# A change to a kernel

A Trainium2 kernel in Tile. Each change is traced through the code before it is run; then its result is given, and at the end why.

## The reference

~~~python
import numpy as np
import jax
import jax.numpy as jnp
def _softmax(x, axis=-1):
    return jax.nn.softmax(x, axis=axis)
def _gelu(x):
    return jax.nn.gelu(x, approximate=True)
def _silu(x):
    return jax.nn.silu(x)
def _sigmoid(x):
    return jax.nn.sigmoid(x)
def _layernorm(x, axis=-1, eps=1e-05):
    m = jnp.mean(x, axis=axis, keepdims=True)
    v = jnp.var(x, axis=axis, keepdims=True)
    return (x - m) / jnp.sqrt(v + eps)
def _scatter_add(tgt, idx, src, axis=0):
    return tgt.at[idx].add(src)
def _segment_sum(src, seg, n):
    return jax.ops.segment_sum(src, seg, n)
kernel_name = 'mk_seq_preln_d1_jaxref_r4_f66671'
def setup_inputs(seed: int=0):
    np.random.seed(seed)
    _w = jnp.asarray
    def _L0_attn_setup():
        import jax, jax.numpy as jnp
        import numpy as np
        import math
        N_HEAD = 16
        N_EMBD = 256
        HEAD_D = N_EMBD // N_HEAD
        BASE = 2500
        def rope(Y):
            d = Y.shape[-1]
            t = Y.shape[-2]
            theta = BASE ** (-2.0 * jnp.arange(d // 2, dtype=Y.dtype) / d)
            theta2 = jnp.concatenate([theta, theta], axis=0)
            pos = jnp.arange(1, t + 1, dtype=Y.dtype)
            C = pos[:, None] * theta2[None, :]
            cos, sin = (jnp.cos(C), jnp.sin(C))
            Y2 = jnp.concatenate([-Y[..., d // 2:], Y[..., :d // 2]], axis=-1)
            return Y * cos + Y2 * sin
        key = jax.random.key(seed)
        ks = jax.random.split(key, 9)
        s = 0.02
        x = jax.random.normal(ks[0], (4, 512, N_EMBD), dtype=jnp.float32)
        Wq = jax.random.normal(ks[1], (N_EMBD, N_EMBD), dtype=jnp.float32) * s
        bq = jnp.zeros((N_EMBD,), dtype=jnp.float32)
        Wk = jax.random.normal(ks[2], (N_EMBD, N_EMBD), dtype=jnp.float32) * s
        bk = jnp.zeros((N_EMBD,), dtype=jnp.float32)
        Wv = jax.random.normal(ks[3], (N_EMBD, N_EMBD), dtype=jnp.float32) * s
        bv = jnp.zeros((N_EMBD,), dtype=jnp.float32)
        Wo = jax.random.normal(ks[4], (N_EMBD, N_EMBD), dtype=jnp.float32) * s
        bo = jnp.zeros((N_EMBD,), dtype=jnp.float32)
        return {'x': x, 'Wq': Wq, 'bq': bq, 'Wk': Wk, 'bk': bk, 'Wv': Wv, 'bv': bv, 'Wo': Wo, 'bo': bo}
    _L0_attn_in = _L0_attn_setup()
    def _L0_ffn_setup():
        import jax, jax.numpy as jnp
        import numpy as np
        BLOCK = 16
        _GRID = jnp.array([0.0, 0.5, 1.0, 1.5, 2.0, 3.0, 4.0, 6.0], dtype=jnp.float32)
        _MID = jnp.array([0.25, 0.75, 1.25, 1.75, 2.5, 3.5, 5.0], dtype=jnp.float32)
        def fp4_quant_dequant(x):
            shape = x.shape
            xb = x.reshape(shape[:-1] + (shape[-1] // BLOCK, BLOCK))
            scale = jnp.max(jnp.abs(xb), axis=-1, keepdims=True) / 6.0
            scale = jnp.maximum(scale, jnp.float32(1e-12))
            xn = xb / scale
            idx = jnp.searchsorted(_MID, jnp.abs(xn))
            q = _GRID[idx] * jnp.sign(xn) * scale
            return q.reshape(shape)
        def fp4_linear(x, w):
            xq = fp4_quant_dequant(x)
            wq = fp4_quant_dequant(w)
            return jnp.einsum('bsk,nk->bsn', xq, wq)
        key = jax.random.key(seed)
        k1, k2, k3, k4 = jax.random.split(key, 4)
        H, I = (256, 704)
        x = jax.random.normal(k1, (4, 1024, H), dtype=jnp.float32)
        w_gate = jax.random.normal(k2, (I, H), dtype=jnp.float32) * 0.02
        w_up = jax.random.normal(k3, (I, H), dtype=jnp.float32) * 0.02
        w_down = jax.random.normal(k4, (H, I), dtype=jnp.float32) * 0.02
        return {'x': x, 'w_gate': w_gate, 'w_up': w_up, 'w_down': w_down}
    _L0_ffn_in = _L0_ffn_setup()
    _d = {'L0_attn_x': _L0_attn_in['x'], 'L0_attn_Wq': _L0_attn_in['Wq'], 'L0_attn_bq': _L0_attn_in['bq'], 'L0_attn_Wk': _L0_attn_in['Wk'], 'L0_attn_bk': _L0_attn_in['bk'], 'L0_attn_Wv': _L0_attn_in['Wv'], 'L0_attn_bv': _L0_attn_in['bv'], 'L0_attn_Wo': _L0_attn_in['Wo'], 'L0_attn_bo': _L0_attn_in['bo'], 'L0_ffn_w_gate': _L0_ffn_in['w_gate'], 'L0_ffn_w_up': _L0_ffn_in['w_up'], 'L0_ffn_w_down': _L0_ffn_in['w_down']}
    _x0 = _d['L0_attn_x']
    _d['L0_attn_x'] = jax.random.normal(jax.random.fold_in(jax.random.key(seed), 1), (2, 2048, 256), dtype=_x0.dtype)
    del _x0
    return _d
def reference(L0_attn_x, L0_attn_Wq, L0_attn_bq, L0_attn_Wk, L0_attn_bk, L0_attn_Wv, L0_attn_bv, L0_attn_Wo, L0_attn_bo, L0_ffn_w_gate, L0_ffn_w_up, L0_ffn_w_down):
    def _L0_attn_ref(x, Wq, bq, Wk, bk, Wv, bv, Wo, bo):
        import jax, jax.numpy as jnp
        import numpy as np
        import math
        N_HEAD = 16
        N_EMBD = 256
        HEAD_D = N_EMBD // N_HEAD
        BASE = 2500
        def rope(Y):
            d = Y.shape[-1]
            t = Y.shape[-2]
            theta = BASE ** (-2.0 * jnp.arange(d // 2, dtype=Y.dtype) / d)
            theta2 = jnp.concatenate([theta, theta], axis=0)
            pos = jnp.arange(1, t + 1, dtype=Y.dtype)
            C = pos[:, None] * theta2[None, :]
            cos, sin = (jnp.cos(C), jnp.sin(C))
            Y2 = jnp.concatenate([-Y[..., d // 2:], Y[..., :d // 2]], axis=-1)
            return Y * cos + Y2 * sin
        b, t, _ = x.shape
        def split_heads(y):
            return y.reshape(b, t, N_HEAD, HEAD_D).transpose(0, 2, 1, 3)
        q = split_heads(x @ Wq.T + bq)
        k = split_heads(x @ Wk.T + bk)
        v = split_heads(x @ Wv.T + bv)
        q, k = (rope(q), rope(k))
        scale = math.sqrt(HEAD_D)
        att = jnp.einsum('bhqd,bhkd->bhqk', q, k) / scale
        mask = jnp.tril(jnp.ones((t, t), dtype=bool))
        att = jnp.where(mask, att, -jnp.inf)
        att = jax.nn.softmax(att, axis=-1)
        y = jnp.einsum('bhqk,bhkd->bhqd', att, v)
        y = y.transpose(0, 2, 1, 3).reshape(b, t, N_EMBD)
        return y @ Wo.T + bo
    def _L0_ffn_ref(x, w_gate, w_up, w_down):
        import jax, jax.numpy as jnp
        import numpy as np
        BLOCK = 16
        _GRID = jnp.array([0.0, 0.5, 1.0, 1.5, 2.0, 3.0, 4.0, 6.0], dtype=jnp.float32)
        _MID = jnp.array([0.25, 0.75, 1.25, 1.75, 2.5, 3.5, 5.0], dtype=jnp.float32)
        def fp4_quant_dequant(x):
            shape = x.shape
            xb = x.reshape(shape[:-1] + (shape[-1] // BLOCK, BLOCK))
            scale = jnp.max(jnp.abs(xb), axis=-1, keepdims=True) / 6.0
            scale = jnp.maximum(scale, jnp.float32(1e-12))
            xn = xb / scale
            idx = jnp.searchsorted(_MID, jnp.abs(xn))
            q = _GRID[idx] * jnp.sign(xn) * scale
            return q.reshape(shape)
        def fp4_linear(x, w):
            xq = fp4_quant_dequant(x)
            wq = fp4_quant_dequant(w)
            return jnp.einsum('bsk,nk->bsn', xq, wq)
        gate = fp4_linear(x, w_gate)
        y = fp4_linear(x, w_up)
        h = jax.nn.silu(gate) * y
        return fp4_linear(h, w_down)
    x = L0_attn_x
    x = x + _L0_attn_ref(_layernorm(x, axis=-1), L0_attn_Wq, L0_attn_bq, L0_attn_Wk, L0_attn_bk, L0_attn_Wv, L0_attn_bv, L0_attn_Wo, L0_attn_bo)
    x = x + _L0_ffn_ref(_layernorm(x, axis=-1), L0_ffn_w_gate, L0_ffn_w_up, L0_ffn_w_down)
    return x
_drawn_inputs = setup_inputs
def setup_inputs(seed=0):
    import zlib
    import numpy as np
    out = dict(_drawn_inputs(seed))
    spreads = {'L0_attn_bq': (0.0, 0.8),
     'L0_attn_bk': (0.0, 0.8),
     'L0_attn_bv': (0.0, 0.3),
     'L0_attn_bo': (0.0, 0.1)}
    factors = {'L0_attn_Wq': 8.0, 'L0_attn_Wk': 8.0, 'L0_attn_Wv': 8.0}
    for name, (base, spread) in spreads.items():
        noise = np.random.default_rng([zlib.crc32(name.encode()), seed]).standard_normal(out[name].shape)
        drawn = base * np.exp(spread * noise) if base else spread * noise
        out[name] = jnp.asarray(drawn.astype(out[name].dtype))
    for name, factor in factors.items():
        out[name] = (out[name] * factor).astype(out[name].dtype)
    return out
~~~

## The kernel

This version passes the check below. Parts that the changes do not touch are left out, as marked.

~~~python
from contextlib import ExitStack
import concourse.bass as bass
import concourse.tile as tile
from concourse import mybir
from concourse._compat import with_exitstack
from concourse.masks import make_identity
F32 = mybir.dt.float32
F32R = mybir.dt.float32r
BF16 = mybir.dt.bfloat16
I32 = mybir.dt.int32
AF = mybir.ActivationFunctionType
ALU = mybir.AluOpType
AX = mybir.AxisListType
PSUM = bass.MemoryType.PSUM
P = 128
N_HEAD = 16
HD = 16
SLOT = 32
STRIP = 64
GROUP = 4
NG = N_HEAD // GROUP
NDUO = N_HEAD // 2
AUG = HD + 1
ROPE_BASE = 2500
LN_EPS = 1e-5
NEG = -1.0e30
CH = 512
TPC = CH // P
BLOCK = 16
ORDERED = (
# ... lines 31 to 35 left out
MAGIC = 1.5 * 2.0**22
EXPONENT = 0x7F800000
NUDGE = 1.0 - 1.5 * 2.0**-23
def merged(*lists):
    lists = [x for x in lists if x]
    done = [0] * len(lists)
    out = []
    while any(d < len(x) for d, x in zip(done, lists)):
        i = min(
            (i for i in range(len(lists)) if done[i] < len(lists[i])),
            key=lambda i: (done[i] + 0.5) / len(lists[i]),
        )
        out.append(lists[i][done[i]])
        done[i] += 1
    return out
# ... lines 51 to 68 left out
):
    nc = tc.nc
    B, T, E = x.shape
    I = w_gate.shape[0]
    NT = T // P
    NC = T // CH
    KE = E // P
    KI = -(-I // P)
    IH = I // 2
    NBLK = E // P
    DUOS = NDUO // NBLK
    HEADS = N_HEAD // NBLK
    const = ctx.enter_context(tc.tile_pool(name="const", bufs=1))
    qry = ctx.enter_context(tc.tile_pool(name="qry", bufs=5))
    spill = ctx.enter_context(
        tc.tile_pool(name="spill", bufs=4, space=bass.MemoryType.DRAM)
    )
    att = ctx.enter_context(tc.tile_pool(name="att", bufs=2))
    exps = ctx.enter_context(tc.tile_pool(name="exps", bufs=4))
    pre = ctx.enter_context(tc.tile_pool(name="pre", bufs=1))
    ffn = ctx.enter_context(tc.tile_pool(name="ffn", bufs=2))
    ps_s = ctx.enter_context(tc.tile_pool(name="ps_s", bufs=3, space=PSUM))
    ps_a = ctx.enter_context(tc.tile_pool(name="ps_a", bufs=1, space=PSUM))
    ps_m = ctx.enter_context(tc.tile_pool(name="ps_m", bufs=1, space=PSUM))
    ident = const.tile([P, P], F32, name="ident")
    make_identity(nc, ident)
    def triangle(name, sign):
        full = pre.tile([P, 2, P], F32, tag="xnT", name="tri")
        nc.gpsimd.memset(full, 0.0)
        for strip in range(2):
            part = full[strip * STRIP : (strip + 1) * STRIP]
            nc.gpsimd.affine_select(
                out=part,
                in_=part,
                compare_op=ALU.is_ge,
                fill=NEG,
                base=0,
                pattern=[[-sign * STRIP, 2], [sign, P]],
                channel_multiplier=-sign,
            )
        t = const.tile([P, 2, P], BF16, name=name)
        nc.vector.tensor_copy(t, full)
        return t
    mask_q = triangle("mask_q", 1)
    mask_k = triangle("mask_k", -1)
    pick = const.tile([P, STRIP], BF16, name="pick")
    for strip in range(2):
        rows = slice(strip * STRIP, (strip + 1) * STRIP)
        nc.vector.tensor_copy(pick[rows], ident[rows, rows])
    less = []
    for d in range(2):
        flat = pre.tile([P, P], F32, tag="cs", name="flat")
        nc.gpsimd.memset(flat, 0.0)
        for h in range(2):
            r = STRIP * h + SLOT * d
            nc.gpsimd.memset(flat[r : r + SLOT], -1.0)
        t = const.tile([P, P], F32R, name=f"less{d}")
        nc.vector.tensor_copy(t, flat)
        less.append(t)
    minus_half = const.tile([P, 1], F32, name="minus_half")
    nc.gpsimd.memset(minus_half, -0.5)
    mslots = const.tile([P, TPC, GROUP, SLOT], F32, name="mslots")
    nc.gpsimd.memset(mslots, 0.0)
    bqk = const.tile([P, 2, 2, NBLK], F32, name="bqk")
    brows = pre.tile([4 * NBLK, P], F32, tag="xn", name="brows", bufs=3)
    for i, vec in enumerate((bq, bk)):
        plain = vec.rearrange("(n o) -> n o", n=NBLK)
        nc.scalar.dma_start(brows[i * NBLK : (i + 1) * NBLK], plain)
        rows = brows[(2 + i) * NBLK : (3 + i) * NBLK]
        for s in range(2):
            nc.scalar.dma_start(
                rows.rearrange("n (h s e) -> n h s e", s=2, e=HD // 2)[:, :, s],
                plain.rearrange("n (h s e) -> n h s e", s=2, e=HD // 2)[:, :, 1 - s],
            )
    bvb = const.tile([P, E], F32, name="bvb")
    bob = const.tile([P, E], F32, name="bob")
# ... lines 145 to 147 left out
    for c in range(NC):
        for blk in range(NBLK):
            kTs[c, blk] = const.tile([P, DUOS, CH], F32R, name=f"kT{c}_{blk}")
            v = const.tile([P, TPC * HEADS * AUG + HD], F32, name=f"v{c}_{blk}")
            vs[c, blk] = v
    wqkT = const.tile([P, KE, 2, 2, E], F32, name="wqkT")
    wvT = const.tile([P, KE, E], F32, name="wvT")
    woT = const.tile([P, KE, E], F32, name="woT")
    wgT = const.tile([P, KE, I], F32, name="wgT")
    wuT = const.tile([P, KE, I], F32, name="wuT")
    wdT = const.tile([P, KI, E], F32, name="wdT")
    def small(cols, name):
        return ps_m.tile([P, CH], F32, tag="pm", name=name)[:, :cols]
    last = {}
    seen = 0
    def in_order():
# ... lines 164 to 170 left out
        for ins in reversed(new):
            if ins.engine not in ORDERED:
                continue
            if ins.engine in last:
                tc.add_manual_dep(
                    ins,
                    last[ins.engine],
                    mybir.DependencyInfo(
                        mybir.DependencyClass.NoSync, mybir.DependencyReason.DATA
                    ),
                    reason="order of tracing",
                )
            last[ins.engine] = ins.name
        seen = len(made)
    def deviation(pool, src):
        stats = pool.tile([P, 6], F32, tag="stats", name="stats")
        mv = pool.tile([P, 2], F32, tag="mv", name="mv")
        ve = pool.tile([P, 1], F32, tag="ve", name="ve")
        rstd = pool.tile([P, 1], F32, tag="rstd", name="rstd")
        nc.vector.bn_stats(stats, src)
        nc.vector.bn_aggr(mv, stats)
        nc.gpsimd.tensor_scalar(ve, mv[:, 1:2], LN_EPS, 1.0, ALU.add, ALU.mult)
        nc.gpsimd.tensor_tensor(rstd, ve, minus_half, ALU.pow)
        return mv, rstd
    def normed(dst, src, mv, rstd):
        nc.vector.tensor_scalar(dst, src, mv[:, 0:1], rstd, ALU.subtract, ALU.mult)
    def fp4(src, engine=nc.gpsimd, step_of=None):
        r, n = src.shape
        nb = n // BLOCK
        def blocks(t):
            return t.rearrange("p (n k) -> p n k", k=BLOCK)
        def spread(t):
            return t.unsqueeze(2).to_broadcast([r, nb, BLOCK])
        scale = ffn.tile([P, nb], F32, tag=f"scale{n}", name="scale")[:r]
        def scaled():
            inv = ffn.tile([P, nb], F32, tag=f"inv{n}", name="inv")[:r]
            nc.vector.tensor_reduce(
                scale, blocks(src), AX.X, ALU.max, apply_absolute_value=True
            )
            nc.vector.tensor_scalar(scale, scale, 1.0 / 6.0, 1e-12, ALU.mult, ALU.max)
            nc.vector.reciprocal(inv, scale)
            nc.gpsimd.tensor_scalar(inv, inv, NUDGE, 1.0, ALU.mult, ALU.mult)
            engine.tensor_tensor(blocks(src), blocks(src), spread(inv), ALU.mult)
        def rounded():
            if step_of:
                step = step_of("step")[:r, :n]
            else:
                step = ffn.tile([P, I], F32, tag="step", name="step", bufs=1)[:r, :n]
            nc.vector.tensor_scalar(
                step.bitcast(I32), src.bitcast(I32), EXPONENT, None, ALU.bitwise_and
            )
            nc.vector.tensor_scalar(step, step, 1.0, MAGIC, ALU.max, ALU.mult)
            engine.tensor_tensor(src, src, step, ALU.add)
            engine.tensor_tensor(src, src, step, ALU.subtract)
            engine.tensor_tensor(blocks(src), blocks(src), spread(scale), ALU.mult)
        return scaled, rounded
    def load_plain(w, tag, pool=pre):
        raw = pool.tile([P, KE, E], F32, tag=tag, name="wraw")
        nc.sync.dma_start(raw, w.rearrange("(r p) i -> p r i", p=P))
        return raw
    def transpose_plain(raw, put):
        pt = small(KE * E, "ptw").rearrange("p (k r o) -> p k r o", k=KE, r=KE)
        for k in range(KE):
            for r in range(KE):
                nc.tensor.transpose(pt[:, k, r, :], raw[:, r, k * P : (k + 1) * P], ident)
        put(pt.rearrange("p k r o -> p k (r o)"))
    def put_exchanged(i):
        def put(pt):
            nc.scalar.copy(wqkT[:, :, i, 0, :], pt)
            for k in range(KE):
                dst = wqkT[:, k, i, 1, :].rearrange("p (h s e) -> p h s e", s=2, e=HD // 2)
                src = pt[:, k].rearrange("p (h s e) -> p h s e", s=2, e=HD // 2)
                for s in range(2):
                    nc.scalar.copy(dst[:, :, s], src[:, :, 1 - s])
        return put
    def load_rounded(w, row, rows, col, cols, put):
        st = {}
        def load():
            raw = ffn.tile([P, E], F32, tag="xn", name="wr", bufs=2)[:rows, :cols]
            nc.sync.dma_start(raw, w[row : row + rows, col : col + cols])
            st["raw"] = raw
            st["scaled"], st["rounded"] = fp4(raw)
        def turn():
            pt = small(KE * P, "ptr").rearrange("p (k o) -> p k o", k=KE)
            for k in range(0, cols, P):
                n = min(P, cols - k)
                nc.tensor.transpose(
                    pt[:n, k // P, :rows], st["raw"][:, k : k + n], ident[:rows, :rows]
                )
            put(pt)
        return [
            (0, load),
            (3, lambda: st["scaled"]()),
            (2, lambda: st["rounded"]()),
            (4, turn),
        ]
    def weight_items():
        items = []
        for w, wT in ((w_gate, wgT), (w_up, wuT)):
            for row in range(0, I, P):
                rows = min(P, I - row)
                def put(pt, wT=wT, row=row, rows=rows):
                    nc.scalar.copy(wT[:, :, row : row + rows], pt[:, :, :rows])
                items.append(load_rounded(w, row, rows, 0, E, put))
        for row in range(0, E, P):
            for col in range(0, I, E):
                cols = min(E, I - col)
                def put(pt, row=row, col=col, cols=cols):
                    for k in range(0, cols, P):
                        n = min(P, cols - k)
                        nc.scalar.copy(
                            wdT[:n, (col + k) // P, row : row + P], pt[:n, k // P, :]
                        )
                items.append(load_rounded(w_down, row, P, col, cols, put))
        return items
    xnTs, qTs = {}, {}
    def norm_steps(b, c):
        st = {}
        def load(i):
            t = c * TPC + i
            if i == 0:
                xnTs[b, c] = pre.tile([P, KE, CH], F32, tag="xnT", name="xnT")
            st[i] = pre.tile([P, E], F32, tag="xn", name="xin", bufs=3)
            nc.sync.dma_start(st[i], x[b, t * P : (t + 1) * P, :])
        def spread(i):
            st[i] = st[i], *deviation(pre, st[i])
        def norm(i):
            st[i], *by = st[i]
            normed(st[i], st[i], *by)
        def turn(i):
            pt = small(KE * P, "ptx").rearrange("p (k o) -> p k o", k=KE)
            for k in range(KE):
                nc.tensor.transpose(pt[:, k, :], st[i][:, k * P : (k + 1) * P], ident)
            nc.scalar.copy(xnTs[b, c][:, :, i * P : (i + 1) * P], pt)
# ... lines 305 to 310 left out
    def project_steps(b, c, blk):
        cols = slice(blk * P, (blk + 1) * P)
        st = {}
        def begin():
            if b == 0:
                nc.gpsimd.memset(vs[c, blk], 1.0)
            st["cs"] = pre.tile([P, 2, CH], F32, tag="cs", name="cs")
            nc.sync.dma_start(
                st["cs"].rearrange("p s q -> p (s q)"),
                rope[:, c * 2 * CH : (c + 1) * 2 * CH],
            )
        def product(i):
            xnT = xnTs[b, c]
            pj = ps_s.tile([P, 2, CH], F32, tag="ps", name="pj")
            t1 = pre.tile([P, CH], F32, tag="t1", name="t1")
            t2 = pre.tile([P, CH], F32R, tag="t2", name="t2")
# ... lines 327 to 346 left out
        def laid_out(i):
            t1, t2 = st["turned"]
            high = pre.tile([P, CH], F32R, tag="high", name="high")
            nc.scalar.copy(high, t1)
            nc.gpsimd.tensor_tensor(t2, t1, high.bitcast(F32), ALU.subtract)
            parts = spill.tile([DUOS, 2, 2, HD, CH], F32, tag="parts", name="parts")
# ... lines 353 to 357 left out
            if i == 0:
                for half in range(2):
                    qTs[b, c, 2 * blk + half] = qry.tile(
# ... lines 361 to 380 left out
        def values():
            pv = small(CH, "pv").rearrange("p (i o) -> p i o", i=TPC)
            for i in range(TPC):
                for k in range(KE):
                    nc.tensor.matmul(
                        pv[:, i, :],
                        lhsT=xnTs[b, c][:, k, i * P : (i + 1) * P],
                        rhs=wvT[:, k, cols],
                        start=(k == 0),
                        stop=(k == KE - 1),
                    )
            nc.vector.tensor_tensor(
                vs[c, blk][:, : TPC * HEADS * AUG].rearrange(
                    "p (i h e) -> p i h e", i=TPC, e=AUG
                )[:, :, :, 1:],
                pv.rearrange("p i (h e) -> p i h e", e=HD),
                bvb[:, cols]
                .rearrange("p (h e) -> p h e", e=HD)
                .unsqueeze(1)
                .to_broadcast([P, TPC, HEADS, HD]),
                ALU.add,
            )
        return [
            (0, begin),
            (4, lambda: product(0)),
            (5, lambda: laid_out(0)),
            (4, lambda: product(1)),
            (5, lambda: laid_out(1)),
            (1, values),
        ]
    def strips(t, h, *rest):
        return t[(slice(STRIP * h, STRIP * (h + 1)), *rest)]
    def masked(sc, h, col, mask):
        for half in range(2):
            at = STRIP * half
            nc.tensor.matmul(
                sc[:, h, col + at : col + at + STRIP],
                lhsT=strips(mask, h, half),
                rhs=strips(pick, h),
                start=False,
                stop=(half == 1),
            )
    maxima = {}
    def max_steps(b, c, g):
        steps = []
        st = {}
        def one(i, kc, d):
            qT = qTs[b, c, g]
            kT = kTs[kc, g // 2]
            if "mx" not in st:
                st["mx"] = att.tile([P, TPC, 2, 2], F32, tag="mx", name="mx")
            if (kc, d) == (0, 0) and c:
                st["parts"] = att.tile([P, 2, 2, NC], F32, tag="parts", name="parts", bufs=3)
            duo = 2 * (g % 2) + d
            cols = CH if kc < c else (i + 1) * P
            sc = ps_s.tile([P, 2, CH], F32, tag="ps", name="sc")
            for h in range(2):
                nc.tensor.matmul(
                    sc[:, h, :cols],
                    lhsT=strips(qT, h, d, slice(i * P, (i + 1) * P)),
                    rhs=strips(kT, h, duo, slice(0, cols)),
                    start=True,
                    stop=(kc < c),
                )
            if kc == c:
                for h in range(2):
                    masked(sc, h, cols - P, mask_q)
            dst = st["mx"][:, i, :, d : d + 1] if c == 0 else st["parts"][:, :, d, kc : kc + 1]
            nc.vector.tensor_reduce(dst, sc[:, :, :cols], AX.X, ALU.max)
            if c and (kc, d) == (c, 1):
                nc.vector.tensor_reduce(
                    st["mx"][:, i].rearrange("p h d -> p (h d)"),
                    st["parts"][:, :, :, : c + 1].rearrange("p h d k -> p (h d) k"),
                    AX.X,
                    ALU.max,
                )
        def split():
            mx = st["mx"].rearrange("p i h d -> p i (h d)")
            nc.vector.tensor_copy(mslots[:, :, :, 0].bitcast(F32R), mx)
            nc.vector.tensor_tensor(mslots[:, :, :, 1], mx, mslots[:, :, :, 0], ALU.subtract)
        def turn():
            pt = small(CH, "ptm").rearrange("p (i q) -> p i q", i=TPC)
            for i in range(TPC):
                nc.tensor.transpose(
                    pt[:, i, :], mslots[:, i].rearrange("p s d -> p (s d)"), ident
                )
            mT = att.tile([P, CH], F32R, tag="mT", name="mT")
            nc.scalar.copy(mT, pt.rearrange("p i q -> p (i q)"))
            maxima[b, c, g] = mT
        for i in range(TPC):
            for kc in range(c + 1):
                for d in range(2):
                    steps.append(lambda i=i, kc=kc, d=d: one(i, kc, d))
        return steps, split, turn
    rows = {}
    def value_steps(b, c, g):
        nk = TPC * (c + 1)
        st = {}
        def offset(j):
            return max(0, j - TPC * c) * P
        def score(j, d):
            qT = qTs[b, c, g]
            kT = kTs[j // TPC, g // 2]
            mT = maxima[b, c, g]
            off = offset(j)
            duo = 2 * (g % 2) + d
            sc = ps_s.tile([P, 2, CH], F32, tag="ps", name="sx")
            ex = exps.tile([P, 2, CH], F32, tag="ex", name="ex")
            st[j, d] = ex
            jj = (j % TPC) * P
            for h in range(2):
                nc.tensor.matmul(
                    sc[:, h, off:],
                    lhsT=strips(kT, h, duo, slice(jj, jj + P)),
                    rhs=strips(qT, h, d, slice(off, CH)),
                    start=True,
                    stop=False,
                )
            for h in range(2):
                nc.tensor.matmul(
                    sc[:, h, off:],
                    lhsT=strips(less[d], h),
                    rhs=strips(mT, h, slice(off, CH)),
                    start=False,
                    stop=(j < TPC * c),
                )
            if j >= TPC * c:
                for h in range(2):
                    masked(sc, h, off, mask_k)
            nc.scalar.activation(ex[:, :, off:], sc[:, :, off:], AF.Exp, scale=HD**-0.5)
        def weigh(j):
            if j == 0:
                st["av"] = ps_a.tile([P, CH], F32, tag="av", name="av")
            v = vs[j // TPC, g // 2]
            off = offset(j)
            for d in range(2):
                for h in range(2):
                    s = 2 * d + h
                    at = ((j % TPC) * HEADS + GROUP * (g % 2) + s) * AUG
                    nc.tensor.matmul(
                        st["av"][SLOT * s : SLOT * (s + 1), off:],
                        lhsT=v[:, at : at + SLOT],
                        rhs=st[j, d][:, h, off:],
                        start=(j == 0),
                        stop=(j == nk - 1),
                    )
        def close():
            st["avs"] = att.tile([P, CH], F32, tag="avs", name="avs", bufs=1)
            nc.scalar.copy(st["avs"], st["av"])
        def divide():
            pt = small(CH, "pty").rearrange("p (i s d) -> p i s d", i=TPC, s=GROUP)
            for i in range(TPC):
                nc.tensor.transpose(
                    pt[:, i].rearrange("p s d -> p (s d)"),
                    st["avs"][:, i * P : (i + 1) * P],
                    ident,
                )
            den = att.tile([P, TPC, GROUP, 1], F32, tag="den", name="den")
            nc.vector.reciprocal(den, pt[:, :, :, 0:1])
            if g == 0:
                rows[b, c] = att.tile([P, TPC, E], F32, tag="y", name="y")
# ... lines 542 to 558 left out
        return steps, divide
    def transposed(src, dst):
        n = src.shape[1]
        for k0 in range(0, n, CH):
            pt = small(CH, "pth").rearrange("p (k o) -> p k o", o=P)
            full = min(TPC, (n - k0) // P)
            rest = min(CH, n - k0) - full * P
            for k in range(full + (rest > 0)):
                m = P if k < full else rest
                at = k0 + k * P
                nc.tensor.transpose(pt[:m, k, :], src[:, at : at + m], ident)
            k1 = k0 // P
            nc.scalar.copy(dst[:, k1 : k1 + full, :], pt[:, :full, :])
            if rest:
                nc.scalar.copy(dst[:rest, k1 + full, :], pt[:rest, full, :])
    def ffn_steps(b, c, i, last=False):
        st = {}
        t = c * TPC + i
        own = None
        def token(slot, tag, bufs):
            nonlocal own
            if not last:
                return ffn.tile([P, E], F32, tag=tag, name=tag, bufs=bufs)
            if own is None:
                own = qry.tile([P, TPC, E], F32, tag="qT", name="own")
            return own[:, slot, :]
        def wide(tag):
            if not last:
                return ffn.tile([P, KI * P], F32, tag=tag, name=tag, bufs=1)
            return exps.tile([P, 2 * CH], F32, tag="ex", name=tag)[:, : KI * P]
        def load():
            st["x0"] = token(0, "x0", 1)
            nc.sync.dma_start(st["x0"], x[b, t * P : (t + 1) * P, :])
        def turn_attended():
            nc.gpsimd.tensor_tensor(st["x0"], st["x0"], bob, ALU.add)
            st["yT"] = token(1, "xT", 2).rearrange("p (k o) -> p k o", k=KE)
            transposed(rows[b, c][:, i, :], st["yT"])
        def attended():
            po = small(E, "po")
            for k in range(KE):
                nc.tensor.matmul(
                    po,
                    lhsT=st["yT"][:, k, :],
# ... lines 602 to 605 left out
            st["x1"] = token(2, "x1", 2)
            nc.vector.tensor_tensor(st["x1"], po, st["x0"], ALU.add)
            st["by"] = deviation(ffn, st["x1"])
        def scaled():
            st["xn"] = token(3, "xn", 2)
            normed(st["xn"], st["x1"], *st["by"])
            first, st["rounded"] = fp4(
                st["xn"], step_of=(lambda _: token(0, "x0", 1)) if last else None
            )
            first()
        def turn_normed():
            st["xrT"] = token(1, "xT", 2).rearrange("p (k o) -> p k o", k=KE)
            transposed(st["xn"], st["xrT"])
        def gated(wT, what):
            pg = ps_s.tile([P, 2, CH], F32, tag="ps", name="pg")
            for half in range(2):
                for k in range(KE):
                    nc.tensor.matmul(
                        pg[:, half, :IH],
                        lhsT=st["xrT"][:, k, :],
                        rhs=wT[:, k, half * IH : (half + 1) * IH],
                        start=(k == 0),
                        stop=(k == KE - 1),
                    )
            if what == "gate":
                st["h"] = wide("h")[:, :I].rearrange("p (a n) -> p a n", a=2)
                nc.scalar.activation(st["h"], pg[:, :, :IH], AF.Tanh, scale=0.5)
                nc.vector.scalar_tensor_tensor(
                    st["h"], st["h"], 1.0, pg[:, :, :IH], ALU.add, ALU.mult
                )
            else:
                nc.vector.scalar_tensor_tensor(
                    st["h"], pg[:, :, :IH], 0.5, st["h"], ALU.mult, ALU.mult
                )
        def scaled_gated():
            st["hf"] = st["h"].rearrange("p a n -> p (a n)")
            first, st["rounded"] = fp4(
                st["hf"], nc.vector if last else nc.gpsimd, wide if last else None
            )
            first()
        def turn_gated():
            st["hrT"] = wide("hrT").rearrange("p (k o) -> p k o", k=KI)
            transposed(st["hf"][:, :CH], st["hrT"])
        def turn_rest():
            transposed(st["hf"][:, CH:], st["hrT"][:, TPC:, :])
        def down():
            po = small(E, "pd")
            for k in range(KI):
                n = min(P, I - k * P)
                nc.tensor.matmul(
                    po,
                    lhsT=st["hrT"][:n, k, :],
# ... lines 658 to 660 left out
                )
            nc.vector.tensor_tensor(st["x1"], po, st["x1"], ALU.add)
            nc.sync.dma_start(out[b, t * P : (t + 1) * P, :], st["x1"])
        return [
            (0, load),
            (3, turn_attended),
            (1.5, attended),
            (3, scaled),
            (2, lambda: st["rounded"]()),
            (4, turn_normed),
            (1.5, lambda: gated(wgT, "gate")),
            (2, lambda: gated(wuT, "up")),
            (2, scaled_gated),
            (3, lambda: st["rounded"]()),
            (6, turn_gated),
            (1, turn_rest),
            (1.5, down),
        ]
    order = [(b, c) for b in range(B) for c in range(NC)]
    slots = NG * len(order)
    def run(steps):
        for step in steps:
            step()
            in_order()
    def placed(steps, lo, hi):
        lags = [lag for lag, _ in steps]
        lags[0] = 0
        at, out = 0, []
        for lag, step in zip(lags, (step for _, step in steps)):
            at += lag
            out.append((lo + (hi - lo) * at / max(sum(lags), 1), step))
        return out
    place = [0]
    for n in range(slots + 1):
        cost = 0.4 * (order[n // NG][1] + 1) if n < slots else 0
        if n:
            cost += 0.6 * (order[(n - 1) // NG][1] + 1)
        place.append(place[-1] + cost)
    main = []
    left, before, behind, divides = [], [], [], []
    for n in range(slots + 1):
        now, end = [], []
        if n < slots:
            now, split, turn = max_steps(*order[n // NG], n % NG)
            end = [split]
        lead = merged(now[:4], behind)
# ... lines 707 to 723 left out
        at, use = place[2 * m - 2], place[2 * m]
# ... lines 725 to 748 left out
    at = 0
    for k in range(len(order) - 1):
        lo = max(at, ready[k])
        last_k = NC - 1 if k < NC - 1 else len(order) - 1
        until = ready[last_k] if k < NC - 1 else end
        at = lo + (until - lo) / (last_k - k)
        if NG * k + 10 < slots:
            at = min(at, lo + (place[NG * k + 10] - lo) / 0.85)
        share = (at - lo) / TPC
        for i in range(TPC):
            side += placed(
                ffn_steps(*order[k], i), lo + i * share, lo + (i + 1.25) * share
            )
    rest = [step for _, step in norm_steps(*order[0])]
    run([rest[0]])
    raw_q = load_plain(wq, "t1")
    run(rest[1:3])
    steps = [step for _, step in project_steps(*order[0], 0)]
    raw_k = load_plain(wk, "high")
    run([steps[0]])
    raw_v = load_plain(wv, "t2")
    transpose_plain(raw_q, put_exchanged(0))
    pt = small(4 * NBLK, "ptb")
    nc.tensor.transpose(pt, brows, ident[: 4 * NBLK, : 4 * NBLK])
    nc.scalar.copy(bqk.rearrange("p a b c -> p (a b c)"), pt)
    run(rest[3:])
    transpose_plain(raw_k, put_exchanged(1))
    run([steps[1]])
    transpose_plain(raw_v, lambda pt: nc.scalar.copy(wvT, pt))
    run(steps[2:])
    run(step for _, step in sorted(main + side, key=lambda at: at[0]))
    tail = []
    at = [0, 0, 1.5, 5.5, 8, 11, 12, 14.5, 17.3, 20, 26.7, 27.2, 28.2]
    for i in range(TPC):
        for n, (_, step) in enumerate(ffn_steps(*order[-1], i, True)):
            tail.append((at[n] + i * (3.5 if n < 6 else 9.5), step))
    run(step for _, step in sorted(tail, key=lambda at: at[0]))
    print("FREE", __import__("concourse.tile").tile.free_sbuf_bytes_per_partition(tc))
def rope_table(t):
    import numpy as np
    half = HD // 2
    theta = np.float32(ROPE_BASE) ** (
        np.float32(-2.0) * np.arange(half, dtype=np.float32) / np.float32(HD)
    )
    theta = np.concatenate([theta, theta]).astype(np.float32)
    angle = np.arange(1, t + 1, dtype=np.float32)[:, None] * theta[None, :]
    sign = np.where(np.arange(HD) < half, -1.0, 1.0).astype(np.float32)
    both = np.stack([np.cos(angle), np.sin(angle) * sign], axis=1).astype(np.float32)
    both = both.reshape(t // CH, CH, 2, HD).transpose(3, 0, 2, 1).reshape(HD, -1)
    return np.ascontiguousarray(np.tile(both, (P // HD, 1)))
_INS = [
# ... lines 800 to 812 left out
def kernel(**inputs):
# ... lines 814 to 823 left out
    for name, a in given.items():
        arrays[f"in_{name}_dram"] = a
        args.append(
            nc.dram_tensor(
# ... lines 828 to 830 left out
    args.append(
        nc.dram_tensor("out_0_dram", shape, _mybir.dt.float32, kind="ExternalOutput").ap()
# ... lines 833 to 838 left out
~~~

## The check

Each version is built for the chip and then run in the instruction-level simulator with its race detector on. The run must end, and the outputs must be finite and agree with the reference within bounds. A version can fail by a data race, a semaphore race, a deadlock, NaN or inf, wrong values, a read of memory that it has not written, or a refusal by the build. The simulator fills memory that was never written with NaN and refuses most reads of bytes that still belong to an earlier tile. Tile gives a tile its slot at its first write; tiles of one tag take their slots in the order in which the code first writes them, while other ready work may be reordered; a deadlock over slots is found when the kernel is built.

## Change 1, to the kernel above

~~~diff
--- before.py
+++ after.py
@@ -92,29 +92,17 @@
     ps_m = ctx.enter_context(tc.tile_pool(name="ps_m", bufs=1, space=PSUM))
     ident = const.tile([P, P], F32, name="ident")
     make_identity(nc, ident)
-    def triangle(name, sign):
-        full = pre.tile([P, 2, P], F32, tag="xnT", name="tri")
-        nc.gpsimd.memset(full, 0.0)
-        for strip in range(2):
-            part = full[strip * STRIP : (strip + 1) * STRIP]
-            nc.gpsimd.affine_select(
-                out=part,
-                in_=part,
-                compare_op=ALU.is_ge,
-                fill=NEG,
-                base=0,
-                pattern=[[-sign * STRIP, 2], [sign, P]],
-                channel_multiplier=-sign,
-            )
-        t = const.tile([P, 2, P], BF16, name=name)
-        nc.vector.tensor_copy(t, full)
-        return t
-    mask_q = triangle("mask_q", 1)
-    mask_k = triangle("mask_k", -1)
-    pick = const.tile([P, STRIP], BF16, name="pick")
-    for strip in range(2):
-        rows = slice(strip * STRIP, (strip + 1) * STRIP)
-        nc.vector.tensor_copy(pick[rows], ident[rows, rows])
+    ahead = const.tile([P, P], F32, name="ahead")
+    nc.gpsimd.memset(ahead, 0.0)
+    nc.gpsimd.affine_select(
+        out=ahead,
+        in_=ahead,
+        compare_op=ALU.is_ge,
+        fill=NEG,
+        base=0,
+        pattern=[[-1, P]],
+        channel_multiplier=1,
+    )
     less = []
     for d in range(2):
         flat = pre.tile([P, P], F32, tag="cs", name="flat")
@@ -197,6 +185,7 @@
     def fp4(src, engine=nc.gpsimd, step_of=None):
         r, n = src.shape
         nb = n // BLOCK
+        st = {}
         def blocks(t):
             return t.rearrange("p (n k) -> p n k", k=BLOCK)
         def spread(t):
@@ -211,19 +200,22 @@
             nc.vector.reciprocal(inv, scale)
             nc.gpsimd.tensor_scalar(inv, inv, NUDGE, 1.0, ALU.mult, ALU.mult)
             engine.tensor_tensor(blocks(src), blocks(src), spread(inv), ALU.mult)
-        def rounded():
+        def moved():
             if step_of:
                 step = step_of("step")[:r, :n]
             else:
                 step = ffn.tile([P, I], F32, tag="step", name="step", bufs=1)[:r, :n]
+            st["step"] = step
             nc.vector.tensor_scalar(
                 step.bitcast(I32), src.bitcast(I32), EXPONENT, None, ALU.bitwise_and
             )
             nc.vector.tensor_scalar(step, step, 1.0, MAGIC, ALU.max, ALU.mult)
             engine.tensor_tensor(src, src, step, ALU.add)
-            engine.tensor_tensor(src, src, step, ALU.subtract)
+        def back():
+            engine.tensor_tensor(src, src, st["step"], ALU.subtract)
+        def unscaled():
             engine.tensor_tensor(blocks(src), blocks(src), spread(scale), ALU.mult)
-        return scaled, rounded
+        return scaled, moved, back, unscaled
     def load_plain(w, tag, pool=pre):
         raw = pool.tile([P, KE, E], F32, tag=tag, name="wraw")
         nc.sync.dma_start(raw, w.rearrange("(r p) i -> p r i", p=P))
@@ -249,7 +241,7 @@
             raw = ffn.tile([P, E], F32, tag="xn", name="wr", bufs=2)[:rows, :cols]
             nc.sync.dma_start(raw, w[row : row + rows, col : col + cols])
             st["raw"] = raw
-            st["scaled"], st["rounded"] = fp4(raw)
+            st["fp4"] = fp4(raw)
         def turn():
             pt = small(KE * P, "ptr").rearrange("p (k o) -> p k o", k=KE)
             for k in range(0, cols, P):
@@ -260,9 +252,11 @@
             put(pt)
         return [
             (0, load),
-            (3, lambda: st["scaled"]()),
-            (2, lambda: st["rounded"]()),
-            (4, turn),
+            (3, lambda: st["fp4"][0]()),
+            (2, lambda: st["fp4"][1]()),
+            (1, lambda: st["fp4"][2]()),
+            (1, lambda: st["fp4"][3]()),
+            (2, turn),
         ]
     def weight_items():
         items = []
@@ -410,16 +404,6 @@
         ]
     def strips(t, h, *rest):
         return t[(slice(STRIP * h, STRIP * (h + 1)), *rest)]
-    def masked(sc, h, col, mask):
-        for half in range(2):
-            at = STRIP * half
-            nc.tensor.matmul(
-                sc[:, h, col + at : col + at + STRIP],
-                lhsT=strips(mask, h, half),
-                rhs=strips(pick, h),
-                start=False,
-                stop=(half == 1),
-            )
     maxima = {}
     def max_steps(b, c, g):
         steps = []
@@ -429,8 +413,10 @@
             kT = kTs[kc, g // 2]
             if "mx" not in st:
                 st["mx"] = att.tile([P, TPC, 2, 2], F32, tag="mx", name="mx")
-            if (kc, d) == (0, 0) and c:
-                st["parts"] = att.tile([P, 2, 2, NC], F32, tag="parts", name="parts", bufs=3)
+            if (kc, d) == (0, 0):
+                st["parts"] = att.tile(
+                    [P, 2, 2, NC + 1], F32, tag="parts", name="parts", bufs=3
+                )
             duo = 2 * (g % 2) + d
             cols = CH if kc < c else (i + 1) * P
             sc = ps_s.tile([P, 2, CH], F32, tag="ps", name="sc")
@@ -440,17 +426,33 @@
                     lhsT=strips(qT, h, d, slice(i * P, (i + 1) * P)),
                     rhs=strips(kT, h, duo, slice(0, cols)),
                     start=True,
-                    stop=(kc < c),
-                )
-            if kc == c:
-                for h in range(2):
-                    masked(sc, h, cols - P, mask_q)
-            dst = st["mx"][:, i, :, d : d + 1] if c == 0 else st["parts"][:, :, d, kc : kc + 1]
-            nc.vector.tensor_reduce(dst, sc[:, :, :cols], AX.X, ALU.max)
-            if c and (kc, d) == (c, 1):
+                    stop=True,
+                )
+            parts = st["parts"]
+            full = cols if kc < c else cols - P
+            if full:
+                at = kc if kc < c else NC
+                nc.vector.tensor_reduce(
+                    parts[:, :, d, at : at + 1], sc[:, :, :full], AX.X, ALU.max
+                )
+            if kc < c:
+                return
+            for h in range(2):
+                over = st["mx"][:, i, h, d : d + 1] if c == 0 else parts[:, h, d, c : c + 1]
+                nc.vector.tensor_tensor_reduce(
+                    out=att.tile([P, P], F32, tag="void", name="void", bufs=1),
+                    in0=sc[:, h, full:cols],
+                    in1=ahead,
+                    scale=1.0,
+                    scalar=parts[:, h, d, NC : NC + 1] if full else NEG,
+                    op0=ALU.add,
+                    op1=ALU.max,
+                    accum_out=over,
+                )
+            if c and d:
                 nc.vector.tensor_reduce(
                     st["mx"][:, i].rearrange("p h d -> p (h d)"),
-                    st["parts"][:, :, :, : c + 1].rearrange("p h d k -> p (h d) k"),
+                    parts[:, :, :, : c + 1].rearrange("p h d k -> p (h d) k"),
                     AX.X,
                     ALU.max,
                 )
@@ -502,12 +504,20 @@
                     lhsT=strips(less[d], h),
                     rhs=strips(mT, h, slice(off, CH)),
                     start=False,
-                    stop=(j < TPC * c),
-                )
+                    stop=True,
+                )
+            nc.scalar.activation(ex[:, :, off:], sc[:, :, off:], AF.Exp, scale=HD**-0.5)
             if j >= TPC * c:
-                for h in range(2):
-                    masked(sc, h, off, mask_k)
-            nc.scalar.activation(ex[:, :, off:], sc[:, :, off:], AF.Exp, scale=HD**-0.5)
+                edge = ex[:, :, off : off + P]
+                nc.gpsimd.affine_select(
+                    out=edge,
+                    in_=edge,
+                    compare_op=ALU.is_ge,
+                    fill=0.0,
+                    base=0,
+                    pattern=[[0, 2], [1, P]],
+                    channel_multiplier=-1,
+                )
         def weigh(j):
             if j == 0:
                 st["av"] = ps_a.tile([P, CH], F32, tag="av", name="av")
@@ -609,10 +619,10 @@
         def scaled():
             st["xn"] = token(3, "xn", 2)
             normed(st["xn"], st["x1"], *st["by"])
-            first, st["rounded"] = fp4(
+            st["fp4"] = fp4(
                 st["xn"], step_of=(lambda _: token(0, "x0", 1)) if last else None
             )
-            first()
+            st["fp4"][0]()
         def turn_normed():
             st["xrT"] = token(1, "xT", 2).rearrange("p (k o) -> p k o", k=KE)
             transposed(st["xn"], st["xrT"])
@@ -639,10 +649,8 @@
                 )
         def scaled_gated():
             st["hf"] = st["h"].rearrange("p a n -> p (a n)")
-            first, st["rounded"] = fp4(
-                st["hf"], nc.vector if last else nc.gpsimd, wide if last else None
-            )
-            first()
+            st["fp4"] = fp4(st["hf"], nc.vector if last else nc.gpsimd, wide if last else None)
+            st["fp4"][0]()
         def turn_gated():
             st["hrT"] = wide("hrT").rearrange("p (k o) -> p k o", k=KI)
             transposed(st["hf"][:, :CH], st["hrT"])
@@ -666,13 +674,17 @@
             (3, turn_attended),
             (1.5, attended),
             (3, scaled),
-            (2, lambda: st["rounded"]()),
-            (4, turn_normed),
+            (2, lambda: st["fp4"][1]()),
+            (1, lambda: st["fp4"][2]()),
+            (1, lambda: st["fp4"][3]()),
+            (2, turn_normed),
             (1.5, lambda: gated(wgT, "gate")),
             (2, lambda: gated(wuT, "up")),
             (2, scaled_gated),
-            (3, lambda: st["rounded"]()),
-            (6, turn_gated),
+            (3, lambda: st["fp4"][1]()),
+            (1.5, lambda: st["fp4"][2]()),
+            (1.5, lambda: st["fp4"][3]()),
+            (3, turn_gated),
             (1, turn_rest),
             (1.5, down),
         ]
@@ -778,10 +790,10 @@
     run(steps[2:])
     run(step for _, step in sorted(main + side, key=lambda at: at[0]))
     tail = []
-    at = [0, 0, 1.5, 5.5, 8, 11, 12, 14.5, 17.3, 20, 26.7, 27.2, 28.2]
+    at = [0, 0, 1.5, 5.5, 8, 8.1, 8.2, 11, 12, 14.5, 17.3, 20, 20.1, 20.2, 26.7, 27.2, 28.2]
     for i in range(TPC):
         for n, (_, step) in enumerate(ffn_steps(*order[-1], i, True)):
-            tail.append((at[n] + i * (3.5 if n < 6 else 9.5), step))
+            tail.append((at[n] + i * (3.5 if n < 8 else 9.5), step))
     run(step for _, step in sorted(tail, key=lambda at: at[0]))
     print("FREE", __import__("concourse.tile").tile.free_sbuf_bytes_per_partition(tc))
 def rope_table(t):
~~~

### Trace

1. The hunks, in order.
- `triangle`, `mask_q`, `mask_k`, `pick` go; `ahead` [P, P] F32 in `const` is built by GpSimd memset and `affine_select`.
- `fp4` splits `rounded` into `moved`, `back`, `unscaled`; tag "step" (`ffn`, bufs=1) now spans two steps.
- `load_rounded`: six steps, lags 0, 3, 2, 1, 1, 2.
- `masked` goes.
- `max_steps`: `parts` grows to NC+1 = 5 columns and exists for c = 0; `stop=True`; a `tensor_tensor_reduce` on the diagonal block writes new tag "void".
- `score`: Exp runs before masking; GpSimd `affine_select` on `ex` (tag "ex", SBUF).
- `ffn_steps`: 17 steps; the tail list `at` and the threshold `n < 8`.

2. Is `ahead` the right mask? With `pattern=[[-1, P]]` and `channel_multiplier=1` the tested value is p - j; `is_ge` keeps 0.0 for j <= p and fills NEG elsewhere. In `one`, `qT` is `lhsT`, so p is the query and j the key of the diagonal block. Keys up to the query survive. It is written under its own name before any read.

3. Does `one` read an unwritten column of `parts`? T = 2048, NC = 4, TPC = 4.
- c=0, i=0: cols = 128, full = 0, no reduce, `scalar` is NEG, `over` is `mx[:, 0, h, d]`. `parts` is allocated here and never touched; a slot comes at the first write, so none is held.
- c=0, i=2: cols = 384, full = 256, column `at = NC` = 4 is written for both h at this d, then read as `scalar`.
- c=2, i=0: kc = 0, 1 write columns 0, 1; kc = 2 has full = 0 and writes column 2 through `accum_out`.
- c=3, i=3: columns 0 to 2, then column 4 from `sc[:, :, :384]`, then column 3.
The closing reduce runs at `c and d`, after the `kc < c` return, and reads `: c + 1`, all written for d = 0 and 1. Column 4 enters only through `scalar`, which by its use seeds the maximum.

4. Operand legality there. `in0` is PSUM, `in1` is SBUF, the pointer scalar is SBUF, all start at partition 0. The Trainium skill, "PSUM — Partial Sum Buffer", allows VectorE one tensor input from PSUM; this has one. "void" is 512 bytes, only written, always by VectorE in tracing order. Space: 512 + 512 bytes and 96 for `parts` come in, 512 + 512 + 128 go out.

5. Removed with `masked`: the TensorE waits on the masks and the `stop` flags, now on the last remaining matmuls. In `max_steps` each h is a single matmul into its own bank of the two-bank tile. In `score`, `start=True` then `start=False` per bank remains. Tile draws the VectorE and ScalarE reads from those writes.

6. Is the mask on `ex` right? Here `kT` is `lhsT`: p is the key, the column is the query. The value is q - p, kept for q >= p, 0.0 otherwise. `ex` is SBUF, legal for GpSimd. It writes after the Exp and before `weigh` reads `st[j, d][:, h, off:]`, all on one tile.

7. Can Exp overflow before the mask? For a future key inside the diagonal block the argument is (s - m)/4, where m covers only past keys. Weights have deviation 0.16, so q and k elements have deviation about 0.16·16 = 2.56, 2.68 with the bias. Then q·k/4 has deviation about 2.68²·4/4 = 7.2. The worst case is an early query, where m is a single score: the difference has deviation about 10, more for large norms. fp32 exp overflows near 88, eight deviations out, and only 32 head-batch pairs times a few early rows are exposed. A large-norm query doubles the spread and still needs over four deviations. Inf is unlikely, not excluded.

8. The "step" slot: one buffer, written by VectorE in `moved`, released after GpSimd's `back`. Can another `moved` be traced in between? If so, with `in_order` chaining GpSimd: moved B's add needs step B, step B needs back A, and back A is chained behind that add. That would be a cycle. `ORDERED` is left out, so GpSimd's membership is not printed.

9. Tokens in `side`. Lags sum: 0, 3, 4.5, 7.5, 9.5, 10.5, 11.5, 13.5, 15, 17, 19, 22, 23.5, 25, 28, 29, 30.5. The span is 1.25 shares. First window 9.5 to 10.5 of 30.5 gives 0.389 to 0.430 share; second window 22 to 23.5 gives 0.902 to 0.963. Token i+1 has 1.389 and 1.902. No `moved` falls into another's window. Across chunks, `lo = max(at, ready[k])` starts k+1 a share after the last token of k begins, past 0.963.

10. Other single-slot tags keep their positions: `turn_normed` at 13.5, `turn_gated` at 28, total 30.5, as before the split (7.5+2+4 and 19+3+6). For weights the total stays 9 and `turn` stays last, so "xn" and the scale tags keep their allocation order. `unscaled` reads `scale` later in tracing order, within the same item's lifetime.

11. Weight items use the same "step" tag, with `moved` at 5/9 and `back` at 6/9 of a span. There are 6 + 6 + 6 = 18 items. Their placement lies in lines 725 to 748, which are left out. Printed constraint: tag "xn" has `bufs=2` and is held from `load` to `turn`, so at most about two items overlap. With even spacing s spans, a neighbour's `moved` lands in the window only for s < 1/9, which two slots forbid. Interleaving with token steps is limited, since `gated` needs `wgT` complete; a `w_down` item beside the first token's window is not decidable from the printed lines.

12. The tail. `at` has 17 entries for 17 steps; n < 8 covers up to `turn_normed` at 11, as n < 6 did. First `moved` at 8 + 3.5i: 8, 11.5, 15, 18.5, with step in `own[:, 0, :]`, per token. Second `moved` at 20 + 9.5i: 20, 29.5, 39, 48.5, with `back` 0.1 and `unscaled` 0.2 later. Does any step fall between? Steps with n < 8 give 18.5 to 18.7 and 21.5 nearby; n >= 8 give 21.5, 28.2, 31, 37.7, 40.5. Nothing lies in 20 to 20.2, 29.5 to 29.7, 39 to 39.2 or 48.5 to 48.7. In the first windows, 12, 14.5 and 17.3 lie outside; turn_normed of i=0 at 11 precedes 11.5. Token 1's `attended` and `scaled` sit at 5 and 9, token 2's at 8.5 and 12.5. The "ex" allocation order is unchanged.

13. `st["fp4"]` is overwritten by `scaled_gated` at step 10, after steps 4 to 6 have been run; each `fp4` call has its own `st`.

14. Weighing. No fault is certain on the printed lines. Possible ones: a slot cycle on "step" through the unprinted weight placement, found at build; a refusal of `tensor_tensor_reduce`, whose operands are legal by step 4; inf in `ex`. The riskiest new access is `back` reading `st["step"]`; the lag `(1, lambda: st["fp4"][2]())` directly after `moved` closes it for tokens, and `bufs=2` on "xn" for neighbouring weights. The forecast is a pass.

Verdict before the run: it passes the check (chance of passing: 62 in 100).

### Result

The version produced NaN or inf.

~~~text
NonfiniteError: dt.float32@sx_477_set:[[1024, 128], [1, 1024]]_acted has 2 nonfinite elements, 0.00152587890625%
~~~

## Trying a fix

Step 7 found this. The `sx` tile is the one `score` passes to Exp; 2 of its 128 × 1024 results (0.00152587890625%) are nonfinite, before `affine_select` can zero them. The full 1024 columns mean `off` is 0. A bound on the diagonal scores before Exp suffices.

~~~diff
--- before.py
+++ after.py
@@ -507,4 +507,7 @@
                     stop=True,
                 )
+            if j >= TPC * c:
+                edge = sc[:, :, off : off + P]
+                nc.vector.tensor_scalar(edge, edge, 256.0, None, ALU.min)
             nc.scalar.activation(ex[:, :, off:], sc[:, :, off:], AF.Exp, scale=HD**-0.5)
             if j >= TPC * c:
~~~

Exp of a future key is now at most exp(64), which is finite, and `affine_select` still replaces it by 0.0. Allowed scores lie near or below 0 after the maximum is subtracted, so 256 leaves them alone. The clamp reads and writes fp32 PSUM after the last matmul and takes no new space. Its risks are the added VectorE step in the ordering and a value fault that the stop hid; both seem small. Chance of passing: 86 in 100.

The patched version passed the check.

The pass confirms that bounding the diagonal scores at 256 is enough, and that the rest of the change holds under this check; the patched version was not run on a chip. It cures the overflow and keeps the masks off TensorE. It gives up letting Exp follow the matmuls directly on diagonal blocks, where a VectorE pass over PSUM now comes between. A key-major mask added there before Exp should also do.

## Why change 1 failed

The rule comes from the check: a nonfinite result of an activation fails, even where a later instruction overwrites it. Before the change, `masked(sc, h, off, mask_k)` added NEG to future keys before the Exp, so the maximum in `mT`, which covers allowed keys only, did not have to bound them. By the code, `fill=0.0` replaces such elements before `weigh` reads them, so likely only the checker objects (not run). The clamp then mainly quiets the check: it touches no allowed score near or below 0, and what it changes at future keys is replaced by 0.0 with or without it.

The trace in hindsight. Step 7 asked the right question and closed it with "Inf is unlikely, not excluded". Its figures 2.56, 2.68 and 7.2 recount correctly, but they assume that x is independent of the weights, and the random keys in `setup_inputs` were not compared. Likely `fold_in(jax.random.key(seed), 1)` yields the same key as `ks[1]`, so early rows of x repeat rows of Wq. One q element then becomes about 0.16 × 256 ≈ 41, and the deviation of the scores against it about 28 (not run).

Step 5 listed "the TensorE waits on the masks and the `stop` flags" as removed with `masked`, and omitted the bound on the Exp input. Step 14 then named inf only as possible, called `back` the riskiest new access and forecast a pass.

The slot cycle on "step" that steps 8 and 11 left open did not occur: the patched version keeps the split of `rounded` and passes.

To carry over. When a causal mask moves from before the Exp to after it while the subtracted maximum still covers only allowed keys, look for a line that bounds the argument at the masked positions. An estimate that assumes independent inputs does not close that risk.
